# A change to a kernel

A Trainium2 kernel in raw Bass. Each change is traced through the code before it is run; then its result is given, and at the end why.

## The inputs

The reference program's inputs, by name, type and shape:

~~~text
L0_attn_X: float32 [8, 512, 128]
L0_attn_W_in: float32 [128, 4096]
L0_attn_b_in: float32 [4096]
L0_attn_W_out: float32 [1024, 128]
L0_attn_b_out: float32 [128]
L0_ffn_W1: float32 [8, 128, 512]
L0_ffn_b1: float32 [8, 512]
L0_ffn_W2: float32 [8, 512, 128]
L0_ffn_b2: float32 [8, 128]
L0_ffn_Wr: float32 [128, 8]
L0_ffn_br: float32 [8]
L1_attn_W_q: float32 [128, 128]
L1_attn_b_q: float32 [128]
L1_attn_W_k: float32 [128, 128]
L1_attn_b_k: float32 [128]
L1_attn_W_v: float32 [128, 128]
L1_attn_b_v: float32 [128]
L1_attn_W_o: float32 [128, 128]
L1_attn_b_o: float32 [128]
L1_ffn_w_router: float32 [128]
L1_ffn_w_block: float32 [128, 128]
~~~

## The kernel

This version passes the check below. Parts that the changes do not touch are left out, as marked.

~~~python
from contextlib import ExitStack
import numpy as np
import concourse.bass as bass
from concourse import mybir
ALU = mybir.AluOpType
ACT = mybir.ActivationFunctionType
AX = mybir.AxisListType
F32 = mybir.dt.float32
F32R = mybir.dt.float32r
P = 128
B, T, D = 8, 512, 128
NC = T // P
H0, E0 = 16, 64
PAIRS = H0 // 2
QUADS = H0 // 4
ATT_EPS = 1e-4
LN_EPS = 1e-5
NE, FF = 8, 512
NF = FF // P
TOP_K = 2
H1, E1 = 16, 8
LIN_EPS = 1e-6
KEEP = T * 3 // 4
NQ = B * QUADS
HR = 6
def build(nc, a, out):
    def scratch(name, shape):
        return nc.dram_tensor(name, shape, F32, kind="Internal").ap()
# ... lines 29 to 32 left out
    with ExitStack() as ctx:
        def both(name, shape):
            return ctx.enter_context(nc.sbuf_tensor(name, shape, F32))
        ident = both("ident", [P, P])
        b1, b2 = both("b1", [P, NE * NF]), both("b2", [P, NE])
# ... lines 38 to 47 left out
        build_rest(nc, ctx, a, ident, front, x1, rwd, out, first)
def product(nc, out, lhsT, rhs, start=True, stop=True):
    for i, (u, v) in enumerate(((0, 0), (1, 0), (0, 1))):
        m = nc.tensor.matmul(out, lhsT[u], rhs[v], start=start and i == 0, stop=stop and i == 2)
    return m
def build_attention(nc, ctx, a, ident, x1, dsum, drec):
    with ExitStack() as own:
        def sb(name, shape, dt=F32):
            return own.enter_context(nc.sbuf_tensor(name, shape, dt))
        def psum(name, shape):
            return own.enter_context(nc.psum_tensor(name, shape, F32))
        def sem(name):
            return ctx.enter_context(nc.semaphore(name))
# ... lines 61 to 137 left out
        N_IN = 5
        PERIODS = range(-1, NQ + 3)
        SLOTS = 4
# ... lines 141 to 173 left out
        def sync(sp):
            X = a["X"].rearrange("(b c p) d -> b p c d", c=NC, p=P)
            def load_x(tile, b, sem):
                sp.dma_start(tile[:, :, :], X[b]).then_inc(sem, 16)
# ... lines 178 to 181 left out
            W = a["W_qkg"].rearrange("p g i e -> p (g i e)")
# ... lines 183 to 205 left out
            def store_x1(b):
                sp.wait_ge(s_pj_free, use["out_t", b] + 1)
                sp.dma_start(x1[b], xc[:, :, :]).then_inc(s_x1_out, 16)
                sp.wait_ge(s_x1_out, 16 * (b + 1))
# ... lines 210 to 218 left out
            return normalizer, store_x1
        def gpsimd(pool):
            nc.gpsimd.memset(ones[:, :], 1.0).then_inc(s_ones, 1)
            nc.gpsimd.memset(head[:, :, :], 0.0).then_inc(s_ones, 1)
            pool.wait_ge(s_ones, 2)
            for v in range(2):
                nc.gpsimd.memset(head[64 * v:64 * v + 64, v, :], 1.0).then_inc(s_ones, 1)
            def squares(j, r):
                g = 2 * j + r
                pool.wait_ge(s_pj_free, use["p", j, 3 * r] + 1)
                if j >= 1:
                    pool.wait_ge(s_pj, use["q2", j - 1] + 1)
                nc.gpsimd.tensor_tensor(sqq[:, r, :], query[:, g % 3, :], query[:, g % 3, :], ALU.mult).then_inc(s_sq, 1)
                pool.wait_ge(s_pj_free, use["p", j, 3 * r + 1] + 1)
                if j >= 1:
                    pool.wait_ge(s_pj, use["k2", j - 1] + 1)
                nc.gpsimd.tensor_tensor(sqk[:, r, :], key[:, g % 3, :], key[:, g % 3, :], ALU.mult).then_inc(s_sq, 1)
            def add_chunks(j, u):
                n = 3 * (4 * j + u)
                pool.wait_ge(s_w, 4 * j + u + 1)
                if j >= 1:
                    pool.wait_ge(s_pj, use["sum", j - 1] + 1)
                nc.gpsimd.tensor_tensor(wsum[:, u, :], w[:, j % 2, u, 0, :], w[:, j % 2, u, 1, :], ALU.add).then_inc(s_added, 1)
                for c in (2, 3):
                    pool.wait_ge(s_added, n + c - 1)
                    nc.gpsimd.tensor_tensor(wsum[:, u, :], wsum[:, u, :], w[:, j % 2, u, c, :], ALU.add).then_inc(s_added, 1)
            def normalize(j):
                q = j % QUADS
                pool.wait_ge(s_bc, 32 * (j + 1))
                pool.wait_ge(s_gated, 2 * (j + 1))
                nc.gpsimd.tensor_tensor(hT[:, j % 2, :, :], hT[:, j % 2, :, :],
                                        gT[:, 2 * q:2 * q + 2, :], ALU.mult).then_inc(s_hT, 1)
            for j in PERIODS:
# ... lines 252 to 256 left out
                if j == -1:
                    for k, (source, hi, lo) in enumerate(weights_to_split()[1:]):
                        pool.wait_ge(s_rest_h, k + 1)
                        nc.gpsimd.tensor_tensor(lo, source, hi.bitcast(F32), ALU.subtract).then_inc(s_rest_l, 1)
                if 0 <= j - 1 < NQ:
                    for u in range(4):
                        add_chunks(j - 1, u)
        def tensor(pe):
            def bank(name):
                n = use[name]
                if n >= 3:
                    pe.wait_ge(s_pj_free, n - 2)
                return n % 3
# ... lines 270 to 276 left out
            def values(b, n):
                c, h = divmod(n, 2)
                if n == 0 and b == 0:
                    pe.wait_ge(s_rest_l, 2)
                product(nc, pj[:, bank(("v", b, n)), :], [x[:, b % 2, c * P:(c + 1) * P] for x in xs],
                        [v[:, h * T:(h + 1) * T] for v in wv]).then_inc(s_pj, 1)
# ... lines 283 to 328 left out
            def sums(j):
                n = bank(("sum", j))
                pe.wait_ge(s_added, 12 * (j + 1))
                for u in range(4):
                    m = nc.tensor.matmul(pj[32 * u:32 * u + 32, n, :], ones[:, :], wsum[:, u, :], start=True, stop=True)
                m.then_inc(s_pj, 1)
            def output(j):
                n = bank(("out", j))
                pe.wait_ge(s_hT, j + 1)
                for r in range(2):
                    m = nc.tensor.matmul(pj[:, n, :], wout[:, 2 * (j % QUADS) + r, :], hT[:, j % 2, r, :],
                                         start=(r == 0), stop=(r == 1))
                m.then_inc(s_pj, 1)
            def turn_output(b):
                n = bank(("out_t", b))
                pe.wait_ge(s_pj_free, use["out", QUADS * b + QUADS - 1] + 1)
                for c in range(NC):
                    m = nc.tensor.transpose(pj[:, n, c * P:(c + 1) * P], oT[:, c * P:(c + 1) * P], ident[:, :])
                m.then_inc(s_pj, 1)
            def step(j, k):
                b, q = divmod(j, QUADS)
                if 0 <= j < NQ:
                    distances(j, k)
                if j + 1 < NQ:
                    for i in ((Q0, K0), (Q1, K1), (G0,), (G1,))[k]:
                        projection(j + 1, i)
                if k == 0 and 0 <= j - 2 < NQ:
                    sums(j - 2)
                if k == 1 and q == 1 and b < B:
                    for n in range(4, 8):
                        values(b, n)
                if k == 1 and 0 <= j - 3 < NQ:
                    output(j - 3)
                if k == 2 and 0 <= j - 1 < NQ:
                    weighted_values(j - 1, 0)
                if k == 2 and q == 2 and b >= 1:
                    turn_output(b - 1)
                if k == 2 and q == 2 and b + 1 < B:
                    turn(b + 1)
                if k == 2 and j + 1 < NQ:
                    squared_lengths(j + 1, "q2", sqq)
                    squared_lengths(j + 1, "k2", sqk)
                if k == 3 and 0 <= j - 1 < NQ:
                    weighted_values(j - 1, 1)
                if k == 3 and q == 0 and b < B:
                    for n in range(4):
                        values(b, n)
# ... lines 376 to 384 left out
        def vector(dve):
            def bank(name):
                n = use[name]
                dve.wait_ge(s_pj, n + 1)
                return n % 3
            def norm_stats(b):
                dve.wait_ge(s_xa, 16 * (b + 1))
                layernorm_stats(nc, dve, xa, 0, stats, mv, b, s_stats, s_mv, holder[:, :])
            def norm_apply(b):
                layernorm_apply(nc, dve, xa, 0, xn, mv, std[:, :], rstd[:, :], b, s_std, s_rstd, s_xn)
            def turned(b):
                for h in range(2):
# ... lines 397 to 400 left out
                    nc.vector.tensor_tensor(xs[1][:, b % 2, half], pj[:, n, 0:T // 2], xs[0][:, b % 2, half].bitcast(F32),
                                            ALU.subtract).then_inc(s_pj_free, 1)
            def values(b, n):
                c, h = divmod(n, 2)
                cols = slice(h * T, (h + 1) * T)
                nc.vector.tensor_tensor(vt[:, c, cols], pj[:, bank(("v", b, n)), :], bv[:, cols], ALU.add).then_inc(s_pj_free, 1)
            def projection(j, i):
                q = j % QUADS
# ... lines 409 to 411 left out
                if part == 0:
                    nc.vector.tensor_scalar(query[:, s, :], source, bias, -2.0, ALU.add, ALU.mult).then_inc(s_pj_free, 1)
                elif part == 1:
                    nc.vector.tensor_scalar(key[:, s, :], source, bias, None, ALU.add).then_inc(s_pj_free, 1)
                else:
                    if j >= QUADS:
                        dve.wait_ge(s_hT, j - QUADS + 1)
                    nc.vector.tensor_scalar(gT[:, 2 * q + r, :], source, bias, None, ALU.add).then_inc(s_pj_free, 1)
            def row_factors():
                dve.wait_ge(s_ident, 16)
                nc.vector.tensor_reduce(row[:, :], ident[:, :].rearrange("p (u r) -> p r u", u=4)[:, 0:4, :],
                                        AX.X, ALU.add).then_inc(s_row, 1)
                dve.wait_ge(s_row, 1)
                nc.vector.tensor_tensor(row_one[:, :], row[:, 0:4:2], row[:, 1:4:2], ALU.subtract).then_inc(s_row, 1)
                nc.vector.tensor_tensor(row_any[:, :], row[:, 0:4:2], row[:, 1:4:2], ALU.add).then_inc(s_row, 1)
                nc.vector.tensor_scalar(row_q[:, 1:2], row[:, 1:2], 0.25, None, ALU.mult).then_inc(s_row, 1)
                dve.wait_ge(s_row, 3)
                nc.vector.tensor_scalar(row_q[:, 0:1], row_any[:, 0:1], 0.25, None, ALU.mult).then_inc(s_row, 1)
                dve.wait_ge(s_row, 5)
            rows = {"q2": (0, qrow, row_q[:, 0:1], row_one[:, 1:2], row_q[:, 1:2]),
                    "k2": (1, krow, row_any[:, 1:2], row_one[:, 0:1], row[:, 3:4])}
            def high_rows(j, name):
                h, out, factor, one, low = rows[name]
                nc.vector.tensor_scalar(high[:, h, :], pj[:, bank((name, j)), :], factor, one,
                                        ALU.mult, ALU.add).then_inc(s_high, 1)
            def all_rows(j, name):
                h, out, factor, one, low = rows[name]
# ... lines 439 to 441 left out
                nc.vector.scalar_tensor_tensor(out[:, j % 2, :], pj[:, use[name, j] % 3, :], low, high[:, h, :].bitcast(F32),
                                               ALU.mult, ALU.subtract).then_inc(s_pj_free, 1)
            def distances(j, k):
                s, r = j % 2, k // 2
# ... lines 446 to 452 left out
            def weighted_values(j, r):
                g = 2 * (j % QUADS) + r
                dve.wait_ge(s_av, 2 * j + r + 1)
                dve.wait_ge(s_pj_free, use["p", j, 3 * r + 2] + 1)
                nc.vector.tensor_tensor(gT[:, g, :], av[:, :], gT[:, g, :], ALU.mult).then_inc(s_gated, 1)
            def sums(j):
                if j >= 1:
                    dve.wait_ge(s_sum_out, 16 * j)
                nc.vector.tensor_scalar(srow[:, :], pj[:, bank(("sum", j)), :], ATT_EPS, None, ALU.add).then_inc(s_pj_free, 1)
            def reciprocals(j):
                dve.wait_ge(s_sum_in, 16 * (j + 1))
                nc.vector.reciprocal(srec[:, :], ssum[:, :]).then_inc(s_rec, 1)
            def output(j):
                n = bank(("out", j))
                if j % QUADS == 0:
                    nc.vector.tensor_scalar(oT[:, :], pj[:, n, :], bout[:, 0:1], None, ALU.add).then_inc(s_pj_free, 1)
                else:
                    dve.wait_ge(s_pj_free, use["out", j - 1] + 1)
                    nc.vector.tensor_tensor(oT[:, :], oT[:, :], pj[:, n, :], ALU.add).then_inc(s_pj_free, 1)
            def add_output(b):
                n = bank(("out_t", b))
                dve.wait_ge(s_xc, 16 * (b + 1))
                nc.vector.tensor_tensor(xc[:, :, :], xc[:, :, :], pj[:, n, :].rearrange("p (c d) -> p c d", c=NC),
                                        ALU.add).then_inc(s_pj_free, 1)
            def step(j, k):
                b, q = divmod(j, QUADS)
                if 0 <= j < NQ:
                    distances(j, k)
                if k == 3 and j + 1 < NQ:
                    high_rows(j + 1, "k2")
                    all_rows(j + 1, "k2")
                if j + 1 < NQ:
                    for i in ((Q0, K0), (Q1, K1), (G0,), (G1,))[k]:
                        projection(j + 1, i)
                if k == 0 and 0 <= j - 2 < NQ:
                    sums(j - 2)
                if k == 0 and q == 2 and b + 1 < B:
                    norm_apply(b + 1)
                if k == 1 and q == 1 and b < B:
                    for n in range(4, 8):
                        values(b, n)
                    if b + 1 < B:
                        norm_stats(b + 1)
                if k == 1 and 0 <= j - 3 < NQ:
                    output(j - 3)
                if k == 2 and 0 <= j - 1 < NQ:
                    weighted_values(j - 1, 0)
                if k == 2 and q == 2 and b >= 1:
                    add_output(b - 1)
                if k == 2 and 0 <= j - 2 < NQ:
                    reciprocals(j - 2)
                if k == 2 and q == 2 and b + 1 < B:
                    turned(b + 1)
                if k == 2 and j + 1 < NQ:
                    high_rows(j + 1, "q2")
                    all_rows(j + 1, "q2")
                if k == 3 and 0 <= j - 1 < NQ:
                    weighted_values(j - 1, 1)
                if k == 3 and q == 0 and b < B:
                    for n in range(4):
                        values(b, n)
# ... lines 514 to 517 left out
            dve.wait_ge(s_w_in, 16)
            nc.vector.tensor_copy(hi, source).then_inc(s_wsplit, 1)
            dve.wait_ge(s_wsplit, 1)
            nc.vector.tensor_tensor(lo, source, hi.bitcast(F32), ALU.subtract).then_inc(s_wsplit, 1)
            dve.wait_ge(s_in, 16 * N_IN)
            row_factors()
# ... lines 524 to 527 left out
        def scalar(act):
            def square_roots(j):
                for u in range(4):
                    r, v = divmod(u, 2)
                    act.wait_ge(s_d2, 8 * j + 4 * r + 4)
                    nc.scalar.activation(w[:, j % 2, u, :, :], w[:, j % 2, u, :, :], ACT.Sqrt).then_inc(s_sqrt, 1)
            def logarithm(j, u):
                act.wait_ge(s_sqrt, j * 4 + u + 1)
                nc.scalar.activation(w[:, j % 2, u, :, :], w[:, j % 2, u, :, :], ACT.Ln, bias=ATT_EPS).then_inc(s_ln, 1)
            def power(j, u):
                act.wait_ge(s_ln, j * 4 + u + 1)
                nc.scalar.activation(w[:, j % 2, u, :, :], w[:, j % 2, u, :, :], ACT.Exp, scale=-2.0).then_inc(s_w, 1)
# ... lines 540 to 551 left out
            act.wait_ge(s_rest_in, 32)
            for source, hi, lo in weights_to_split()[1:]:
                nc.scalar.copy(hi, source).then_inc(s_rest_h, 1)
            for j in range(NQ - 1):
                weights(j)
            return square_roots, logarithm, power
        signals = {"use": use, "pj_free": s_pj_free, "d2": s_d2, "added": s_added, "gated": s_gated, "x1_out": s_x1_out}
        return sync, gpsimd, tensor, vector, scalar, signals
def layernorm_stats(nc, dve, x, b, stats, mv, n, s_stats, s_mv, holder):
    nc.vector.memset(holder, 0.0)
# ... lines 562 to 567 left out
def layernorm_apply(nc, dve, x, b, xn, mv, std, rstd, n, s_std, s_rstd, s_xn):
    dve.wait_ge(s_std, n + 1)
    nc.vector.reciprocal(rstd, std).then_inc(s_rstd, 1)
    dve.wait_ge(s_rstd, n + 1)
    for c in range(NC):
        nc.vector.tensor_scalar(xn[:, c, :], chunk(x, b, c), mv[:, c, 0:1], rstd[:, c:c + 1],
                                ALU.subtract, ALU.mult).then_inc(s_xn, 1)
def root(nc, act, std, mv, n, s_mv, s_std):
    act.wait_ge(s_mv, NC * (n + 1))
    nc.scalar.activation(std, mv[:, :, 1], ACT.Sqrt, bias=LN_EPS).then_inc(s_std, 1)
def chunk(x, b, c):
    return x[:, bass.ds(b * NC + c, 1), :].rearrange("p o d -> p (o d)")
def build_rest(nc, ctx, a, ident, front, x1, rwd, out, first):
    att_sync, att_gpsimd, att_tensor, att_vector, att_scalar, att = first
    use = att["use"]
    holder, b1, b2, wr, br, etri, stats_f, mv_f, std_f, rstd_f, lg, pr, m4, i4, gt, eq, rank, rw = front
    with ExitStack() as own:
        def sb(name, shape, dt=F32):
            return own.enter_context(nc.sbuf_tensor(name, shape, dt))
        def psum(name, shape):
            return own.enter_context(nc.psum_tensor(name, shape, F32))
        w1 = sb("w1", [P, NE, FF])
        w2 = sb("w2", [P, NE * NF, D])
        hr = sb("hr", [P, HR, T])
        x_first = sb("x_first", [P, NC, D])
        rwT = sb("rwT", [NE, T])
        w1s = [sb("w1_h", [P, NE, FF], F32R), sb("w1_l", [P, NE, FF], F32R)]
        xs = [sb("xs_h", [P, 2, T], F32R), sb("xs_l", [P, 2, T], F32R)]
        xn_f = sb("xn_f", [P, NC, D])
        xT_f = sb("xT_f", [P, T])
        ye = sb("ye", [P, T])
        rb0 = sb("rb0", [P, NE, T])
        yT = sb("yT", [P, T])
        x = sb("x", [P, B * NC, D])
        rb1 = sb("rb1", [P, NE, T])
        rb = [rb0, rb1]
        wq = sb("wq", [P, D])
        bq = sb("bq", [P, 1])
        wkv = sb("wkv", [P, 2 * D])
        bkv = sb("bkv", [P, 2 * D])
        wo = sb("wo", [P, D])
        bo = sb("bo", [P, D])
        wrt = sb("wrt", [P, D])
        wblk = sb("wblk", [P, D])
        dec = sb("dec", [P, NC])
        hmask = sb("hmask", [P, D + H1])
        ttri = sb("ttri", [P, (2 * NC - 1) * P])
        stats_t = sb("stats_t", [P, NC, 6])
        mv_t = sb("mv_t", [P, NC, 2])
        std_t = sb("std_t", [P, NC])
        rstd_t = sb("rstd_t", [P, NC])
        xn_t = sb("xn_t", [P, NC, D])
        xT_t = sb("xT_t", [P, T])
        qT = sb("qT", [P, T])
        kv = sb("kv", [P, NC, 2 * D + 1])
        kvm = sb("kvm", [P, D + H1])
        den = sb("den", [P, NC, H1])
        rden = sb("rden", [P, NC, H1])
        o1 = sb("o1", [P, NC, D])
        o1T = sb("o1T", [P, T])
        prod = sb("prod", [P, NC, D])
        score = sb("score", [P, NC])
        scr = w1[:, :, :].rearrange("p (i c) t -> p i c t", i=2)
        above = sb("above", [P, 2, NC])
        keep = sb("keep", [P, 2, NC])
        gel, res = o1, prod
        z = psum("z", [P, 2, T])
        y = psum("y", [P, 2, T])
        tb = psum("tb", [P, 2, T])
        ta = psum("ta", [P, T])
        fa = psum("fa", [P, T])
        names = """in_x in_b2 in_rest_x in_last_x in_front in_tail ones2 w1s chain_f chain_t
                 stats_f mv_f std_f rstd_f xn_f turn_f xT_f logits exp rw rwT_ps rwT rwd rb xs z hr y ye ya yT_ps
                 stats_t mv_t std_t rstd_t xn_t turn_t xT_t qT_ps qT kv_ps kv kvm_ps kvm nd_ps o1 o1T_ps o1T y1_ps
                 score_col score_ps blk gel res out_dma""".split()
        S = {n: ctx.enter_context(nc.semaphore("r_" + n)) for n in names}
        in_w1 = [ctx.enter_context(nc.semaphore(f"s_in_w1_{e}")) for e in range(NE)]
        in_w2 = [ctx.enter_context(nc.semaphore(f"s_in_w2_{e}")) for e in range(NE)]
        NU = NE * NF
        AHEAD = 6
        front_loads = [
            (wr[:, :], a["Wr"]), (br[:, :], a["br"].partition_broadcast(P)),
            (etri[:, :, :], a["c_etri"]), (b1[:, :], a["b1"]),
        ]
        tail_loads = [
            (wq[:, :], a["W_q"]), (bq[:, :], a["b_q"].rearrange("(p o) -> p o", o=1)),
            (wkv[:, :], a["W_kv"]), (bkv[:, :], a["b_kv"].partition_broadcast(P)),
            (wo[:, :], a["W_o"]), (bo[:, :], a["b_o"].partition_broadcast(P)),
            (wrt[:, :], a["w_router"].partition_broadcast(P)), (wblk[:, :], a["w_block"]),
            (dec[:, :], a["c_dec"]), (hmask[:, :], a["c_hmask"]), (ttri[:, :], a["c_ttri"]),
        ]
        N_F = 13
        N_T = 13
        def over(t, n):
            t = t[tuple(slice(None) for _ in t.shape)]
            return t.unsqueeze(len(t.shape)).to_broadcast(list(t.shape) + [n])
        def every(t, n):
            t = t[tuple(slice(None) for _ in t.shape)]
            return t.unsqueeze(1).to_broadcast([t.shape[0], n] + list(t.shape[1:]))
        nat = "p (c d) -> p c d"
        def front_bank(f):
            return y[:, 1, :] if f == 0 else fa[:, :]
        block = ctx.enter_context(nc.Block())
        @block.sync
        def _(sp):
            normalizer, store_x1 = att_sync(sp)
            def load_experts(es):
                for e in es:
                    sp.dma_start(w1[:, e, :], a["W1"][e]).then_inc(in_w1[e], 16)
                    sp.dma_start(w2[:, e * NF:(e + 1) * NF, :], a["W2"][e].rearrange("(k p) d -> p k d", p=P)).then_inc(in_w2[e], 16)
            def spread_routing(f):
                sp.wait_ge(S["rwT"], f + 1)
                sp.dma_start(rwd[f % 2], rwT[:, :]).then_inc(S["rwd"], 16)
                sp.wait_ge(S["rwd"], 16 * (f + 1))
                if f == 0:
                    sp.wait_ge(att["added"], 12 * (NQ - 1))
                    sp.wait_ge(att["gated"], 2 * (NQ - 1))
                sp.dma_start(rb[f % 2][:, :, :], rwd[f % 2].partition_broadcast(P)).then_inc(S["rb"], 16)
            def store(t):
                sp.wait_ge(S["res"], t + 1)
                sp.dma_start(out[t].rearrange("(c p) d -> p c d", p=P), res[:, :, :]).then_inc(S["out_dma"], 16)
            sp.wait_ge(att["pj_free"], use["p", NQ - 1, 5] + 1)
            sp.dma_start(x_first[:, :, :], x1[0]).then_inc(S["in_x"], 16)
            for dst, src in front_loads:
                sp.dma_start(dst, src).then_inc(S["in_front"], 16)
            load_experts(range(0, 4))
            normalizer(NQ - 3)
            load_experts(range(4, NE))
            sp.dma_start(b2[:, :], a["b2"].rearrange("e d -> d e"), allow_slow_non_contiguous=True).then_inc(S["in_b2"], 16)
            normalizer(NQ - 2)
            spread_routing(0)
            sp.wait_ge(att["added"], 12 * NQ)
            sp.wait_ge(att["gated"], 2 * NQ)
            sp.dma_start(x[:, 0:(B - 1) * NC, :].rearrange("p (b c) d -> p b c d", c=NC),
                         x1[0:B - 1].rearrange("b p c d -> p b c d")).then_inc(S["in_rest_x"], 16)
            normalizer(NQ - 1)
            store_x1(B - 1)
            sp.dma_start(x[:, (B - 1) * NC:, :], x1[B - 1]).then_inc(S["in_last_x"], 16)
            for dst, src in tail_loads:
                sp.dma_start(dst, src).then_inc(S["in_tail"], 16)
            spread_routing(1)
            spread_routing(2)
            for t in range(B):
                store(t)
                if t + 3 < B:
                    spread_routing(t + 3)
            sp.wait_ge(S["out_dma"], 16 * B)
        @block.gpsimd
        def _(pool):
            att_gpsimd(pool)
            pool.wait_ge(att["x1_out"], 16 * B)
            nc.gpsimd.memset(kv[:, :, 2 * D:2 * D + 1], 1.0).then_inc(S["ones2"], 1)
        @block.scalar
        def _(act):
            def root_f(f):
                root(nc, act, std_f[:, :], mv_f, f, S["mv_f"], S["std_f"])
            def turned_f(f):
                act.wait_ge(S["turn_f"], f + 1)
                nc.scalar.copy(xT_f[:, :], front_bank(f)).then_inc(S["xT_f"], 1)
            def exponential(f):
                act.wait_ge(S["chain_f"], N_F * f + 3)
                nc.scalar.activation(pr[:, :, :], lg[:, :, :], ACT.Exp).then_inc(S["exp"], 1)
            def turned_routing(f):
                act.wait_ge(S["rwT_ps"], f + 1)
                if f >= 1:
                    act.wait_ge(S["rwd"], 16 * f)
                nc.scalar.copy(rwT[:, :], front_bank(f)[0:NE, :]).then_inc(S["rwT"], 1)
            def root_t(t, n):
                root(nc, act, std_t[:, :], mv_t, 2 * t + n, S["mv_t"], S["std_t"])
            def turned_t(t, n):
                act.wait_ge(S["turn_t"], 2 * t + n + 1)
                nc.scalar.copy(xT_t[:, :], ta[:, :]).then_inc(S["xT_t"], 1)
            def relu_q(t):
                act.wait_ge(S["qT_ps"], t + 1)
                nc.scalar.activation(qT[:, :], ta[:, :], ACT.Relu, bias=bq[:, 0:1]).then_inc(S["qT"], 1)
            def turned_o1(t):
                act.wait_ge(S["o1T_ps"], t + 1)
                nc.scalar.copy(o1T[:, :], ta[:, :]).then_inc(S["o1T"], 1)
            def gelu(t):
                act.wait_ge(S["blk"], t + 1)
                nc.scalar.activation(gel[:, :, :], tb[:, 0, :].rearrange(nat, c=NC), ACT.Gelu_apprx_tanh).then_inc(S["gel"], 1)
            def hidden(n):
                act.wait_ge(S["z"], n + 1)
                nc.scalar.activation(hr[:, n % HR, :], z[:, n % 2, :], ACT.Relu, bias=b1[:, n % NU:n % NU + 1]).then_inc(S["hr"], 1)
            def step(b, k):
                t, u, f = b - 1, b - 2, b + 1
                if 0 <= u < B:
                    if k == 3:
                        turned_t(u, 1)
                    if k == 6:
                        gelu(u)
                if 0 <= t < B:
                    if k == 11:
                        root_t(t, 0)
                    if k == 16:
                        turned_t(t, 0)
                    if k == 19:
                        relu_q(t)
                    if k == 26:
                        turned_o1(t)
                    if k == 31:
                        root_t(t, 1)
                if (b, k) == (0, 2):
                    turned_routing(0)
                if f < B:
                    if k == 17:
                        root_f(f)
                    if k == 20:
                        turned_f(f)
                    if k == 23:
                        exponential(f)
                    if k == 30:
                        turned_routing(f)
                if b < B:
                    hidden(b * NU + k)
            square_roots, logarithm, power = att_scalar(act)
            square_roots(NQ - 1)
# ... lines 785 to 787 left out
            for u in range(4):
# ... lines 789 to 792 left out
                power(NQ - 1, u)
            act.wait_ge(S["in_front"], 16 * len(front_loads))
            for b in range(B + 2):
                if b == 1:
                    act.wait_ge(S["in_tail"], 16 * len(tail_loads))
                for k in range(NU):
                    step(b, k)
        @block.tensor
        def _(pe):
            def turn_f(f):
                pe.wait_ge(S["xn_f"], NC * (f + 1))
                if f == 0:
                    pe.wait_ge(att["d2"], 8 * NQ)
                if f == 1:
                    pe.wait_ge(att["gated"], 2 * NQ)
                if f >= 2:
                    pe.wait_ge(S["chain_t"], N_T * (f - 2) + 1)
                for c in range(NC):
                    m = nc.tensor.transpose(front_bank(f)[:, c * P:(c + 1) * P], xn_f[:, c, :], ident[:, :])
                m.then_inc(S["turn_f"], 1)
            def logits(f):
                pe.wait_ge(S["xT_f"], f + 1)
                for c in range(NC):
                    m = nc.tensor.matmul(front_bank(f)[:, c * NE:(c + 1) * NE], xT_f[:, c * P:(c + 1) * P], wr[:, :],
                                         start=(c == 0), stop=True, skip_group_check=True)
                m.then_inc(S["logits"], 1)
            def turn_routing(f):
                pe.wait_ge(S["rw"], f + 1)
                for c in range(NC):
                    m = nc.tensor.transpose(front_bank(f)[0:NE, c * P:(c + 1) * P], rw[:, c, :], ident[:, :])
                m.then_inc(S["rwT_ps"], 1)
            def turn_sum(t):
                pe.wait_ge(S["ya"], (NE - 1) * (t + 1))
                pe.wait_ge(S["rwT"], min(t + 2, B))
                for c in range(NC):
                    m = nc.tensor.transpose(fa[:, c * P:(c + 1) * P], yT[:, c * P:(c + 1) * P], ident[:, :])
                m.then_inc(S["yT_ps"], 1)
            def turn_t(t, n):
                pe.wait_ge(S["xn_t"], NC * (2 * t + n + 1))
                for c in range(NC):
                    m = nc.tensor.transpose(ta[:, c * P:(c + 1) * P], xn_t[:, c, :], ident[:, :])
                m.then_inc(S["turn_t"], 1)
            def qkv(t):
                if t >= 1:
                    pe.wait_ge(S["chain_t"], N_T * t)
                pe.wait_ge(S["xT_t"], 2 * t + 1)
                nc.tensor.matmul(ta[:, :], wq[:, :], xT_t[:, :], start=True, stop=True).then_inc(S["qT_ps"], 1)
                for c in range(NC):
                    m = nc.tensor.matmul(tb[:, c // 2, (c % 2) * 2 * D:(c % 2 + 1) * 2 * D], xT_t[:, c * P:(c + 1) * P],
                                         wkv[:, :], start=(c % 2 == 0), stop=True, skip_group_check=True)
                m.then_inc(S["kv_ps"], 1)
            def keys_values(t):
                pe.wait_ge(S["kv"], t + 1)
                pe.wait_ge(S["qT"], t + 1)
                for c in range(NC):
                    m = nc.tensor.matmul(ta[:, 0:D + 1], kv[:, c, 0:D], kv[:, c, D:2 * D + 1], start=(c == 0), stop=(c == NC - 1))
                m.then_inc(S["kvm_ps"], 1)
            def numerators(t):
                pe.wait_ge(S["kvm"], t + 1)
                for c in range(NC):
                    m = nc.tensor.matmul(tb[:, c // 2, (c % 2) * 2 * D:(c % 2) * 2 * D + D + H1], qT[:, c * P:(c + 1) * P],
                                         kvm[:, :], start=(c % 2 == 0), stop=True, skip_group_check=True)
                m.then_inc(S["nd_ps"], 1)
            def turn_o1(t):
                pe.wait_ge(S["o1"], t + 1)
                for c in range(NC):
                    m = nc.tensor.transpose(ta[:, c * P:(c + 1) * P], o1[:, c, :], ident[:, :])
                m.then_inc(S["o1T_ps"], 1)
            def linear_output(t):
                pe.wait_ge(S["o1T"], t + 1)
                for c in range(NC):
                    m = nc.tensor.matmul(tb[:, 0, c * P:(c + 1) * P], o1T[:, c * P:(c + 1) * P], wo[:, :],
                                         start=(c == 0), stop=True, skip_group_check=True)
                m.then_inc(S["y1_ps"], 1)
            def scores(t):
                pe.wait_ge(S["score_col"], t + 1)
                for c in range(NC):
                    m = nc.tensor.transpose(tb[:, 1, c * P:(c + 1) * P], score[:, c:c + 1].to_broadcast([P, P]), ident[:, :])
                m.then_inc(S["score_ps"], 1)
            def processed(t):
                pe.wait_ge(S["xT_t"], 2 * t + 2)
                for c in range(NC):
                    m = nc.tensor.matmul(tb[:, 0, c * P:(c + 1) * P], xT_t[:, c * P:(c + 1) * P], wblk[:, :],
                                         start=(c == 0), stop=True, skip_group_check=True)
                m.then_inc(S["blk"], 1)
            def hidden(n):
                b, k = n // NU, n % NU
                if k == 0:
                    pe.wait_ge(S["xs"], 2 * b + 2)
                if n >= 2:
                    pe.wait_ge(S["hr"], n - 1)
                if b == 0 and k % NF == 0:
                    pe.wait_ge(S["w1s"], 2 * (k // NF) + 2)
                product(nc, z[:, n % 2, :], [w[:, k // NF, (k % NF) * P:(k % NF + 1) * P] for w in w1s],
                        [v[:, b % 2, :] for v in xs]).then_inc(S["z"], 1)
            def expert(n):
                b, k, g, i = n // NU, n % NU, n // NF, n % NF
                if i == 0 and g >= 2:
                    pe.wait_ge(S["ye"], g - 1)
                if b == 0 and i == 0:
                    pe.wait_ge(in_w2[g], 16)
                if n == NF:
                    pe.wait_ge(S["rwT"], 1)
                pe.wait_ge(S["hr"], n + 1)
                m = nc.tensor.matmul(y[:, g % 2, :], w2[:, k, :], hr[:, n % HR, :], start=(i == 0), stop=(i == NF - 1))
                if i == NF - 1:
                    m.then_inc(S["y"], 1)
            def step(b, k):
                t, u, f = b - 1, b - 2, b + 1
                if 0 <= u < B:
                    if k == 0:
                        processed(u)
                if 0 <= t < B:
                    if k == 3:
                        turn_sum(t)
                    if k == 10:
                        turn_t(t, 0)
                    if k == 13:
                        qkv(t)
                    if k == 16:
                        keys_values(t)
                    if k == 18:
                        numerators(t)
                    if k == 20:
                        turn_o1(t)
                    if k == 23:
                        linear_output(t)
                    if k == 29:
                        turn_t(t, 1)
                        scores(t)
                if f < B:
                    if k == 14:
                        turn_f(f)
                    if k == 17:
                        logits(f)
                    if k == 24:
                        turn_routing(f)
                if (b, k) == (0, 0):
                    sums(NQ - 1)
                if (b, k) == (0, 2):
                    output(NQ - 2)
                if (b, k) == (0, 14):
                    output(NQ - 1)
                if (b, k) == (0, 16):
                    turn_output(B - 1)
                if b < B:
                    n = b * NU + k
                    expert(n)
                    if n + AHEAD < B * NU:
                        hidden(n + AHEAD)
            weighted_values, sums, output, turn_output = att_tensor(pe)
            sums(NQ - 2)
            output(NQ - 3)
            pe.wait_ge(S["in_front"], 16 * len(front_loads))
            turn_f(0)
            logits(0)
# ... lines 949 to 954 left out
            for b in range(B + 2):
                if b == 1:
                    pe.wait_ge(S["in_tail"], 16 * len(tail_loads))
                for k in range(NU):
                    step(b, k)
        @block.vector
        def _(dve):
            V = nc.vector
            place = {}
            def link(chain, per_batch, b, ins):
                place[chain] = place.get(chain, 0) % per_batch + 1
                ins.then_inc(S[chain], 1)
                dve.wait_ge(S[chain], per_batch * b + place[chain])
            def front_stats(f):
                if f == 1:
                    dve.wait_ge(S["in_rest_x"], 16)
                if f == B - 1:
                    dve.wait_ge(S["in_last_x"], 16)
                source, i = (x, f) if f else (x_first, 0)
                layernorm_stats(nc, dve, source, i, stats_f, mv_f, f, S["stats_f"], S["mv_f"], holder[:, :])
            def front_norm(f):
                source, i = (x, f) if f else (x_first, 0)
                layernorm_apply(nc, dve, source, i, xn_f, mv_f, std_f[:, :], rstd_f[:, :], f, S["std_f"], S["rstd_f"], S["xn_f"])
            def lf(f, ins):
                link("chain_f", N_F, f, ins)
            def lt(t, ins):
                link("chain_t", N_T, t, ins)
            def softmax_start(f):
                dve.wait_ge(S["logits"], f + 1)
                lf(f, V.tensor_tensor(lg[:, :, :], front_bank(f)[:, 0:NC * NE].rearrange("p (c e) -> p c e", c=NC),
                                      every(br, NC), ALU.add))
                lf(f, V.tensor_reduce(m4[:, :], lg[:, :, :], AX.X, ALU.max))
                lf(f, V.tensor_tensor(lg[:, :, :], lg[:, :, :], over(m4, NE), ALU.subtract))
            def softmax_end(f):
                dve.wait_ge(S["exp"], f + 1)
                lf(f, V.tensor_reduce(m4[:, :], pr[:, :, :], AX.X, ALU.add))
                lf(f, V.reciprocal(i4[:, :], m4[:, :]))
                lf(f, V.tensor_tensor(pr[:, :, :], pr[:, :, :], over(i4, NE), ALU.mult))
# ... lines 993 to 999 left out
            def routing(f):
                lf(f, V.tensor_reduce(rank[:, :, :], gt[:, :, :, :], AX.X, ALU.add))
                lf(f, V.scalar_tensor_tensor(rw[:, :, :], rank[:, :, :], float(TOP_K), pr[:, :, :], ALU.is_lt, ALU.mult))
                lf(f, V.tensor_reduce(m4[:, :], rw[:, :, :], AX.X, ALU.add))
                lf(f, V.reciprocal(i4[:, :], m4[:, :]))
                V.tensor_tensor(rw[:, :, :], rw[:, :, :], over(i4, NE), ALU.mult).then_inc(S["rw"], 1)
            def hand_over(f):
                dve.wait_ge(S["xT_f"], f + 1)
                V.tensor_copy(xs[0][:, f % 2, :], xT_f[:, :]).then_inc(S["xs"], 1)
                dve.wait_ge(S["xs"], 2 * f + 1)
                V.tensor_tensor(xs[1][:, f % 2, :], xT_f[:, :], xs[0][:, f % 2, :].bitcast(F32), ALU.subtract).then_inc(S["xs"], 1)
            def add_experts(t):
                dve.wait_ge(S["yT_ps"], t + 1)
                xc = x[:, t * NC:(t + 1) * NC, :]
                lt(t, V.tensor_tensor(xc, xc, fa[:, :].rearrange(nat, c=NC), ALU.add))
            def tail_stats(t, n):
                layernorm_stats(nc, dve, x, t, stats_t, mv_t, 2 * t + n, S["stats_t"], S["mv_t"], holder[:, :])
            def tail_norm(t, n):
                layernorm_apply(nc, dve, x, t, xn_t, mv_t, std_t[:, :], rstd_t[:, :], 2 * t + n,
                                S["std_t"], S["rstd_t"], S["xn_t"])
            def add_kv_bias(t):
                dve.wait_ge(S["kv_ps"], t + 1)
                lt(t, V.tensor_tensor(kv[:, :, 0:2 * D], tb[:, :, :].rearrange("p g (c d) -> p (g c) d", c=2),
                                      every(bkv, NC), ALU.add))
            def decayed_keys(t):
                V.scalar_tensor_tensor(kv[:, :, 0:D], kv[:, :, 0:D], 0.0, over(dec, D), ALU.max, ALU.mult).then_inc(S["kv"], 1)
            def mask_heads(t):
                dve.wait_ge(S["kvm_ps"], t + 1)
                V.tensor_tensor(kvm[:, 0:D], ta[:, 0:D], hmask[:, 0:D], ALU.mult)
                V.tensor_scalar(kvm[:, D:D + H1], hmask[:, D:D + H1], ta[:, D:D + 1], None, ALU.mult).then_inc(S["kvm"], 1)
            nd = tb[:, :, :].rearrange("p g (c d) -> p (g c) d", c=2)
            def denominators(t):
                dve.wait_ge(S["nd_ps"], t + 1)
                lt(t, V.tensor_tensor(den[:, :, :], nd[:, :, D:D + H1], over(dec, H1), ALU.mult))
                lt(t, V.tensor_scalar(den[:, :, :], den[:, :, :], LIN_EPS, None, ALU.add))
                lt(t, V.reciprocal(rden[:, :, :], den[:, :, :]))
                lt(t, V.tensor_tensor(rden[:, :, :], rden[:, :, :], over(dec, H1), ALU.mult))
            def divide(t):
                V.tensor_tensor(o1[:, :, :].rearrange("p c (h e) -> p c h e", e=E1),
                                nd[:, :, 0:D].rearrange("p c (h e) -> p c h e", e=E1), over(rden, E1), ALU.mult).then_inc(S["o1"], 1)
            def add_linear(t):
                xc = x[:, t * NC:(t + 1) * NC, :]
                dve.wait_ge(S["y1_ps"], t + 1)
                if t >= 1:
                    dve.wait_ge(S["out_dma"], 16 * t)
                lt(t, V.tensor_tensor(prod[:, :, :], tb[:, 0, :].rearrange(nat, c=NC), every(bo, NC), ALU.add))
                lt(t, V.tensor_tensor(xc, xc, prod[:, :, :], ALU.add))
            def token_scores(t):
                dve.wait_ge(S["xn_t"], NC * (2 * t + 2))
                lt(t, V.tensor_tensor(prod[:, :, :], xn_t[:, :, :], every(wrt, NC), ALU.mult))
                V.tensor_reduce(score[:, :], prod[:, :, :], AX.X, ALU.add).then_inc(S["score_col"], 1)
            def token_ranks(t, c):
                dve.wait_ge(S["score_ps"], t + 1)
                V.tensor_scalar(scr[:, 0, c, :], tb[:, 1, :], score[:, c:c + 1], None, ALU.is_gt, ALU.add, accum_out=above[:, 0, c:c + 1])
                ins = V.scalar_tensor_tensor(scr[:, 1, c, :], tb[:, 1, :], score[:, c:c + 1],
                                             ttri[:, (NC - 1 - c) * P:(2 * NC - 1 - c) * P], ALU.is_equal, ALU.mult,
                                             accum_out=above[:, 1, c:c + 1])
                if c == NC - 1:
                    lt(t, ins)
            def kept(t):
                lt(t, V.tensor_tensor(above[:, 0, :], above[:, 0, :], above[:, 1, :], ALU.add))
                V.tensor_scalar(keep[:, 0, :], above[:, 0, :], float(KEEP), None, ALU.is_lt)
                lt(t, V.tensor_scalar(keep[:, 1, :], above[:, 0, :], float(KEEP), None, ALU.is_ge))
            def result_others(t):
                for c in range(NC):
                    ins = V.scalar_tensor_tensor(res[:, c, :], xn_t[:, c, :], keep[:, 1, c:c + 1], chunk(x, t, c), ALU.mult, ALU.add)
                lt(t, ins)
            def result_kept(t):
                dve.wait_ge(S["gel"], t + 1)
                for c in range(NC):
                    ins = V.scalar_tensor_tensor(res[:, c, :], gel[:, c, :], keep[:, 0, c:c + 1], res[:, c, :], ALU.mult, ALU.add)
                ins.then_inc(S["res"], 1)
            def split_w1(e):
                dve.wait_ge(in_w1[e], 16)
                V.tensor_copy(w1s[0][:, e, :], w1[:, e, :]).then_inc(S["w1s"], 1)
                dve.wait_ge(S["w1s"], 2 * e + 1)
                V.tensor_tensor(w1s[1][:, e, :], w1[:, e, :], w1s[0][:, e, :].bitcast(F32), ALU.subtract).then_inc(S["w1s"], 1)
            def weigh(g):
                b, e = g // NE, g % NE
                dve.wait_ge(S["y"], g + 1)
                if e == 0:
                    dve.wait_ge(S["rb"], 16 * (b + 1))
                    if b >= 1:
                        dve.wait_ge(S["yT_ps"], b)
                elif g >= 2:
                    dve.wait_ge(S["ya"], (NE - 1) * b + e - 1)
                V.scalar_tensor_tensor(yT[:, :] if e == 0 else ye[:, :], y[:, g % 2, :], b2[:, e:e + 1],
                                       rb[b % 2][:, e, :], ALU.add, ALU.mult).then_inc(S["ye"], 1)
            def add_weighed(g):
                b, e = g // NE, g % NE
                if e:
                    dve.wait_ge(S["ye"], g + 1)
                    V.tensor_tensor(yT[:, :], yT[:, :], ye[:, :], ALU.add).then_inc(S["ya"], 1)
            def step(b, k):
                t, u, f = b - 1, b - 2, b + 1
                n = b * NU + k
                if k % NF == 1 and 0 <= n // NF - 2 < B * NE:
                    weigh(n // NF - 2)
                if k % NF == 2 and 0 <= n // NF - 2 < B * NE:
                    add_weighed(n // NF - 2)
                if 0 <= u < B:
                    if 2 <= k < 2 + NC:
# ... lines 1102 to 1134 left out
                    if k == 22:
                        softmax_start(f)
                    if k == 24:
                        softmax_end(f)
                    if k == 25:
                        expert_ranks(f)
                    if k == 26:
                        routing(f)
                if (b, k) == (0, 5):
                    sums(NQ - 1)
                if (b, k) == (0, 6):
                    output(NQ - 2)
                if (b, k) == (0, 8):
                    dve.wait_ge(S["in_b2"], 16)
                    dve.wait_ge(att["added"], 12 * NQ)
                if (b, k) == (0, 9):
                    reciprocals(NQ - 1)
                if (b, k) == (0, 19):
                    output(NQ - 1)
                if (b, k) == (0, 21):
                    add_output(B - 1)
            att_step, weighted_values, sums, reciprocals, output, add_output = att_vector(dve)
            att_step(NQ - 1, 0)
            dve.wait_ge(S["in_x"], 16)
            front_stats(0)
            for k in range(1, 4):
                att_step(NQ - 1, k)
            sums(NQ - 2)
            output(NQ - 3)
            dve.wait_ge(att["added"], 12 * (NQ - 1))
            front_norm(0)
            split_w1(0)
            dve.wait_ge(S["turn_f"], 1)
            V.tensor_copy(xT_f[:, :], front_bank(0)).then_inc(S["xT_f"], 1)
            hand_over(0)
            dve.wait_ge(S["in_front"], 16 * len(front_loads))
            softmax_start(0)
            reciprocals(NQ - 2)
            for e in range(1, 4):
                split_w1(e)
            weighted_values(NQ - 1, 0)
            softmax_end(0)
            expert_ranks(0)
# ... lines 1178 to 1181 left out
            for b in range(B + 2):
                if b == 1:
                    dve.wait_ge(S["in_tail"], 16 * len(tail_loads))
                    dve.wait_ge(S["ones2"], 1)
                for k in range(NU):
                    step(b, k)
def constants():
# ... lines 1189 to 1193 left out
    head = np.arange(D) // E1
    hmask = np.concatenate([head[:, None] == head[None, :], head[:, None] == np.arange(H1)[None, :]], 1).astype(f)
    e = np.arange(NE)
    etri = np.broadcast_to((e[None, :] < e[:, None]).astype(f), (P, NE, NE)).copy()
# ... lines 1198 to 1201 left out
def kernel(**inputs):
# ... lines 1203 to 1225 left out
    a = {k: nc.dram_tensor(f"in_{k}", v.shape, F32, kind="ExternalInput").ap() for k, v in arrays.items()}
    out = nc.dram_tensor("out", (B, T, D), F32, kind="ExternalOutput").ap()
# ... lines 1228 to 1231 left out
~~~

## The check

Each version is built for the chip and then run in the instruction-level simulator with its race detector on. The run must end, and the outputs must be finite and agree with the reference within bounds. A version can fail by a data race, a semaphore race, a deadlock, NaN or inf, wrong values, a read of memory that it has not written, or a refusal by the build. The simulator fills memory that was never written with NaN and refuses most reads of bytes that still belong to an earlier tile.

## Change 1, to the kernel above

~~~diff
--- before.py
+++ after.py
@@ -586,7 +586,10 @@
             return own.enter_context(nc.sbuf_tensor(name, shape, dt))
         def psum(name, shape):
             return own.enter_context(nc.psum_tensor(name, shape, F32))
-        w1 = sb("w1", [P, NE, FF])
+        with ExitStack() as until_split:
+            w1 = until_split.enter_context(nc.sbuf_tensor("w1", [P, NE, FF], F32))
+        w2_l = sb("w2_l", [P, NE * (NF - 1), D], F32R)
+        scr = sb("scr", [P, 2, T])
         w2 = sb("w2", [P, NE * NF, D])
         hr = sb("hr", [P, HR, T])
         x_first = sb("x_first", [P, NC, D])
@@ -627,16 +630,18 @@
         o1T = sb("o1T", [P, T])
         prod = sb("prod", [P, NC, D])
         score = sb("score", [P, NC])
-        scr = w1[:, :, :].rearrange("p (i c) t -> p i c t", i=2)
         above = sb("above", [P, 2, NC])
         keep = sb("keep", [P, 2, NC])
+        w2s = [sb("w2_h", [P, NE * (NF - 1), D], F32R), w2_l]
+        HP = 5
+        hrs = [sb("hr_h", [P, HP, T], F32R), sb("hr_l", [P, HP, T], F32R)]
         gel, res = o1, prod
         z = psum("z", [P, 2, T])
         y = psum("y", [P, 2, T])
         tb = psum("tb", [P, 2, T])
         ta = psum("ta", [P, T])
         fa = psum("fa", [P, T])
-        names = """in_x in_b2 in_rest_x in_last_x in_front in_tail ones2 w1s chain_f chain_t
+        names = """w2s lo in_x in_b2 in_rest_x in_last_x in_front in_tail ones2 w1s chain_f chain_t
                  stats_f mv_f std_f rstd_f xn_f turn_f xT_f logits exp rw rwT_ps rwT rwd rb xs z hr y ye ya yT_ps
                  stats_t mv_t std_t rstd_t xn_t turn_t xT_t qT_ps qT kv_ps kv kvm_ps kvm nd_ps o1 o1T_ps o1T y1_ps
                  score_col score_ps blk gel res out_dma""".split()
@@ -664,6 +669,10 @@
         def every(t, n):
             t = t[tuple(slice(None) for _ in t.shape)]
             return t.unsqueeze(1).to_broadcast([t.shape[0], n] + list(t.shape[1:]))
+        def in_parts(n):
+            return n >= NU and n % NF > 0
+        def part(n):
+            return n // NF * (NF - 1) + n % NF - 1
         nat = "p (c d) -> p c d"
         def front_bank(f):
             return y[:, 1, :] if f == 0 else fa[:, :]
@@ -717,6 +726,11 @@
             att_gpsimd(pool)
             pool.wait_ge(att["x1_out"], 16 * B)
             nc.gpsimd.memset(kv[:, :, 2 * D:2 * D + 1], 1.0).then_inc(S["ones2"], 1)
+            for n in range(NU, B * NU):
+                if in_parts(n):
+                    pool.wait_ge(S["hr"], n + 1)
+                    nc.gpsimd.tensor_tensor(hrs[1][:, part(n) % HP, :], hr[:, n % HR, :],
+                                            hrs[0][:, part(n) % HP, :].bitcast(F32), ALU.subtract).then_inc(S["lo"], 1)
         @block.scalar
         def _(act):
             def root_f(f):
@@ -748,6 +762,9 @@
                 nc.scalar.activation(gel[:, :, :], tb[:, 0, :].rearrange(nat, c=NC), ACT.Gelu_apprx_tanh).then_inc(S["gel"], 1)
             def hidden(n):
                 act.wait_ge(S["z"], n + 1)
+                if in_parts(n):
+                    nc.scalar.activation(hrs[0][:, part(n) % HP, :], z[:, n % 2, :], ACT.Relu,
+                                         bias=b1[:, n % NU:n % NU + 1])
                 nc.scalar.activation(hr[:, n % HR, :], z[:, n % 2, :], ACT.Relu, bias=b1[:, n % NU:n % NU + 1]).then_inc(S["hr"], 1)
             def step(b, k):
                 t, u, f = b - 1, b - 2, b + 1
@@ -894,7 +911,14 @@
                 if n == NF:
                     pe.wait_ge(S["rwT"], 1)
                 pe.wait_ge(S["hr"], n + 1)
-                m = nc.tensor.matmul(y[:, g % 2, :], w2[:, k, :], hr[:, n % HR, :], start=(i == 0), stop=(i == NF - 1))
+                if in_parts(n):
+                    if b == 1 and i == 1:
+                        pe.wait_ge(S["w2s"], 2 * (NF - 1) * (k // NF + 1))
+                    pe.wait_ge(S["lo"], part(n) - part(NU + 1) + 1)
+                    m = product(nc, y[:, g % 2, :], [w[:, part(k), :] for w in w2s],
+                                [v[:, part(n) % HP, :] for v in hrs], start=False, stop=(i == NF - 1))
+                else:
+                    m = nc.tensor.matmul(y[:, g % 2, :], w2[:, k, :], hr[:, n % HR, :], start=(i == 0), stop=(i == NF - 1))
                 if i == NF - 1:
                     m.then_inc(S["y"], 1)
             def step(b, k):
@@ -1050,8 +1074,8 @@
                 V.tensor_reduce(score[:, :], prod[:, :, :], AX.X, ALU.add).then_inc(S["score_col"], 1)
             def token_ranks(t, c):
                 dve.wait_ge(S["score_ps"], t + 1)
-                V.tensor_scalar(scr[:, 0, c, :], tb[:, 1, :], score[:, c:c + 1], None, ALU.is_gt, ALU.add, accum_out=above[:, 0, c:c + 1])
-                ins = V.scalar_tensor_tensor(scr[:, 1, c, :], tb[:, 1, :], score[:, c:c + 1],
+                V.tensor_scalar(scr[:, 0, :], tb[:, 1, :], score[:, c:c + 1], None, ALU.is_gt, ALU.add, accum_out=above[:, 0, c:c + 1])
+                ins = V.scalar_tensor_tensor(scr[:, 1, :], tb[:, 1, :], score[:, c:c + 1],
                                              ttri[:, (NC - 1 - c) * P:(2 * NC - 1 - c) * P], ALU.is_equal, ALU.mult,
                                              accum_out=above[:, 1, c:c + 1])
                 if c == NC - 1:
@@ -1074,6 +1098,13 @@
                 V.tensor_copy(w1s[0][:, e, :], w1[:, e, :]).then_inc(S["w1s"], 1)
                 dve.wait_ge(S["w1s"], 2 * e + 1)
                 V.tensor_tensor(w1s[1][:, e, :], w1[:, e, :], w1s[0][:, e, :].bitcast(F32), ALU.subtract).then_inc(S["w1s"], 1)
+            def split_w2(e):
+                parts = slice((NF - 1) * e, (NF - 1) * (e + 1))
+                source = w2[:, NF * e + 1:NF * (e + 1), :]
+                V.tensor_copy(w2s[0][:, parts, :], source).then_inc(S["w2s"], NF - 1)
+                dve.wait_ge(S["w2s"], (NF - 1) * (2 * e + 1))
+                V.tensor_tensor(w2s[1][:, parts, :], source, w2s[0][:, parts, :].bitcast(F32),
+                                ALU.subtract).then_inc(S["w2s"], NF - 1)
             def weigh(g):
                 b, e = g // NE, g % NE
                 dve.wait_ge(S["y"], g + 1)
@@ -1153,6 +1184,11 @@
                     output(NQ - 1)
                 if (b, k) == (0, 21):
                     add_output(B - 1)
+                if 25 <= n < 25 + NE:
+                    if n == 25:
+                        dve.wait_ge(att["x1_out"], 16 * B)
+                    dve.wait_ge(in_w2[n - 25], 16)
+                    split_w2(n - 25)
             att_step, weighted_values, sums, reciprocals, output, add_output = att_vector(dve)
             att_step(NQ - 1, 0)
             dve.wait_ge(S["in_x"], 16)
~~~

### Trace

1. The diff, hunk by hunk.
- Hunk 1: `w1` (16 KiB per partition) is freed at once. `w2_l` [128,24,128] F32R (12288 B) and `scr` [128,2,512] (4096 B) are allocated next, together exactly 16384 B.
- Hunk 2: the old `scr` view of `w1` goes. New tensors are `w2_h` (12288 B), `hr_h` and `hr_l` ([128,5,512], 10240 B each), with HP = 5. New semaphores are `w2s` and `lo`.
- Hunk 3: `in_parts(n)` is n ≥ 32 and n % 4 > 0; `part(n)` = 3·(n//4) + n%4 − 1.
- Hunk 4: a GpSimd loop writes `hrs[1]` from `hr` and `hrs[0]`, waits on `hr`, increments `lo`.
- Hunk 5: a second Relu on ScalarE writes `hrs[0]`, with no increment.
- Hunk 6: TensorE `expert` uses `product` on `w2s`, `hrs` into `y`, waiting on `w2s` and `lo`.
- Hunk 7: `token_ranks` writes `scr[:, 0, :]` and `scr[:, 1, :]` for every c.
- Hunks 8, 9: `split_w2` on VectorE at n = 25..32.

2. Space. Growth is 12288 + 2·10240 = 32768 B, if `w2_l` and `scr` take the bytes of `w1`. Earlier `own` tensors in KiB: w1 16, w2 16, hr 12, x_first 2, rwT 2, w1s 32, xs 8, xn_f 2, xT_f 2, ye 2, rb0 16, yT 2, x 16, rb1 16 = 144. Then wq 0.5, wkv 1, bkv 1, wo, bo, wrt, wblk 2, hmask 0.56, ttri 3.5, xn_t 2, xT_t 2, qT 2, kv 4.02, kvm 0.56, den and rden 0.5, o1, o1T, prod 6, small ones 0.3: about 26. Total about 170, after the change 202 KiB. The Trainium skill, SBUF page, gives about 208 KiB usable. The `both` tensors are partly left out: ident 0.5 and b1, b2 0.16 are printed, the front ones are not. The total cannot be formed in bytes; a refusal for space is possible and not shown.

3. Counts on `w2s`. `split_w2(e)` adds 3 after the copy and waits for 3(2e+1): 3, 9, ..., 45. It adds 3 more after the subtraction. TensorE waits `2 * (NF - 1) * (k // NF + 1)` at b = 1, i = 1: 6 for k = 1, 48 for k = 29. These match the value after each subtraction. `part(k)` for k = 1..31 spans 0..23, and `split_w2` maps `w2[:, 4e+1:4e+4]` to slots 3e..3e+2. The indices agree.

4. Can the new waits deadlock? `expert(33)` needs `split_w2(0)` (vector n = 25); `expert(61)` needs `split_w2(7)` (vector n = 32). Vector n = 33 runs `weigh(6)`, which needs only `expert(27)`. `att["x1_out"] ≥ 128` comes from `store_x1(B-1)`, which needs `add_output(B-1)` at vector (0,21), before n = 25. No cycle appears.

5. Counts on `lo`. `part(33)` = 24, so `expert(33)` waits 1, `expert(35)` waits 3, `expert(37)` waits 27−24+1 = 4, `expert(255)` waits 191−24+1 = 168 = 7·24. GpSimd increments once per such n, in order. The count is exact.

6. Who writes `hrs[0]` before its reads? The unsignalled Relu precedes the signalled one on ScalarE, and GpSimd waits `S["hr"] ≥ n+1`. The Trainium skill, PSUM page, calls the ScalarE queue strict FIFO, which speaks of issue order. The passing code has the same form in `mask_heads`, but that alone closes nothing; this order is likely and not proved.

7. Slot reuse of `hrs` against TensorE reads. TensorE order: step m runs `expert(m)` then `hidden(m+6)`. ScalarE `hidden(n)` waits `S["z"] ≥ n+1`, so it follows `expert(n−6)` and all matmuls before, which complete in program order per the TensorE page. The previous user of slot `part(n) % 5` is part(n)−5:
- n = 4g+1: part 3g−5 = 3(g−2)+1, index 4g−6 = n−7.
- n = 4g+2: part 3(g−2)+2, index n−7.
- n = 4g+3: part 3(g−1), index 4g−3 = n−6.
All are ≤ n−6. Check with n = 39: part 29, slot 4, earlier user part 24, n = 33. `expert(33)` precedes `hidden(39)`. That `expert` also waited on `lo`, so the GpSimd reads of `hrs[0]` and of `hr[:, n % 6]` (earlier user n−6) are over. The reuse is closed by `act.wait_ge(S["z"], n + 1)`.

8. PSUM flags. i = 0 keeps the plain matmul with `start=True`; i = 1..3 accumulate with `start=False`, `stop` on the last product of i = 3. Bank `y[:, g % 2]` has one group open. No fault.

9. `w2_l` on the bytes of `w1`. Readers of `w1` are `split_w1(e)` on VectorE; only e = 0..3 are printed, and the calls for 4..7 are left out. TensorE `hidden(28)` at step 22 waits `S["w1s"] ≥ 16`, and vector `weigh(4)` at n = 25 needs `expert(19)` only. Each `split_w2` waits on `w2s` after its own copy before writing `w2_l`, behind all earlier VectorE work if the left-out calls stand before n = 25. `w1` is loaded by DMA under its own name and read under it before `w2_l` is first written. The suspicion stays small.

10. `w2_h`, `hr_h`, `hr_l` lie at the end of the allocation, on bytes that attention tensors may have held. `split_w2` waits `att["x1_out"] ≥ 16 * B`; GpSimd has the same wait. ScalarE writes `hr_h` first at n = 33, after `z ≥ 34`, so after `expert(27)` and TensorE's `turn_output(B-1)` at (0,16). It has no wait on `x1_out`, so the store from `xc` is ordered with it only if the bytes differ; the attention layout is left out.

11. The shared `scr`. Before, `scr[:, 0, c, :]` and `scr[:, 1, c, :]` were rows c and 4+c of `w1`, distinct for every c. Now, for c = 0..3, `V.tensor_scalar(scr[:, 0, :], ...)` writes the same 2 KiB four times per batch, and the second instruction writes `scr[:, 1, :]` four times. Only `if c == NC - 1: lt(t, ins)` increments and waits. What stands between c = 0 and c = 1 (vector k = 2, 3 for u = 0, n = 66, 67)? `dve.wait_ge(S["score_ps"], t + 1)` is already met and names TensorE. `add_weighed(14)` at n = 66 comes before `token_ranks` in the step. k = 3 has no `weigh`. The c = 0 writes carry no semaphore, so no wait can name them until a later VectorE increment. The t and f work at k = 2, 3 is left out; the TensorE schedule starts `turn_sum` at k = 3 and front work at k = 14, so a self-wait there is not evident. The Trainium skill, VectorE page, says the drain between DVE instructions is no visibility fence, measured for read-after-write; it does not say how write-after-write behaves. The old code kept these targets apart, and `weigh` waits on `ya` before overwriting `ye` on the same engine. The printed lines leave two same-engine writes to `scr[:, 0, :]` unordered.

12. Weighing. A space refusal (step 2) would come first but cannot be shown; the visible sum is under the limit by about 5 KiB and the reuse of `w1` fits exactly. Steps 9 and 10 rest on unseen lines. Step 11 arises on every schedule at n = 67, though the data in `scr` is never read and a same-engine write pair may be accepted in queue order, which would let the version pass. The forecast is a data race on `scr`.

Verdict before the run: it fails with a data race (chance of passing: 40 in 100).

### Result

The version failed with a data race.

~~~text
RaceCondition: Single-core race (core 0)
WRITE(scr) without proper synchronization with prior op WRITE(scr) which is DVE instruction #1169, but this WRITE is only synchronized with DVE instructions through #1167.
Prior Instruction I-12961 : DVE TensorScalarPtr wait:S[r_score_ps]>=1 out=[dt.float32@scr_set:[[1024, 128], [1, 512]], dt.float32@above_set:[[8, 128], [1, 1]]] in=[dt.float32@tb_set+512:[[1024, 128], [1, 512]], dt.float32@score_set:[[4, 128], [1, 1]]] op0=AluOpType.is_gt reverse0=False op1=AluOpType.add reverse1=False apply_transpose=False is_tensor_scalar_addr=False is_scalar_tensor_tensor=False is_tensor_tensor_scan=False negate_second_output=False 
Current Instruction I-12964 : DVE TensorScalarPtr wait:S[r_score_ps]>=1 out=[dt.float32@scr_set:[[1024, 128], [1, 512]], dt.float32@above_set+1:[[8, 128], [1, 1]]] in=[dt.float32@tb_set+512:[[1024, 128], [1, 512]], dt.float32@score_set+1:[[4, 128], [1, 1]]] op0=AluOpType.is_gt reverse0=False op1=AluOpType.add reverse1=False apply_transpose=False is_tensor_scalar_addr=False is_scalar_tensor_tensor=False is_tensor_tensor_scan=False negate_second_output=False 
~~~

## Trying a fix

Step 11 found this. Prior #1169 (I-12961, `above_set`) is c = 0's `V.tensor_scalar` and I-12964 (`above_set+1`) is c = 1's, synchronized only through #1167. `scr[:, 1, :]` has the same slip. Each chunk needs a counted completion before the next; keeping one slot spares space.

~~~diff
--- before.py
+++ after.py
@@ -642,5 +642,5 @@
         ta = psum("ta", [P, T])
         fa = psum("fa", [P, T])
-        names = """w2s lo in_x in_b2 in_rest_x in_last_x in_front in_tail ones2 w1s chain_f chain_t
+        names = """scr_free w2s lo in_x in_b2 in_rest_x in_last_x in_front in_tail ones2 w1s chain_f chain_t
                  stats_f mv_f std_f rstd_f xn_f turn_f xT_f logits exp rw rwT_ps rwT rwd rb xs z hr y ye ya yT_ps
                  stats_t mv_t std_t rstd_t xn_t turn_t xT_t qT_ps qT kv_ps kv kvm_ps kvm nd_ps o1 o1T_ps o1T y1_ps
@@ -1075,4 +1075,6 @@
             def token_ranks(t, c):
                 dve.wait_ge(S["score_ps"], t + 1)
+                if c:
+                    dve.wait_ge(S["scr_free"], (NC - 1) * t + c)
                 V.tensor_scalar(scr[:, 0, :], tb[:, 1, :], score[:, c:c + 1], None, ALU.is_gt, ALU.add, accum_out=above[:, 0, c:c + 1])
                 ins = V.scalar_tensor_tensor(scr[:, 1, :], tb[:, 1, :], score[:, c:c + 1],
@@ -1081,4 +1083,6 @@
                 if c == NC - 1:
                     lt(t, ins)
+                else:
+                    ins.then_inc(S["scr_free"], 1)
             def kept(t):
                 lt(t, V.tensor_tensor(above[:, 0, :], above[:, 0, :], above[:, 1, :], ALU.add))
~~~

The second instruction of chunks 0 to 2 increments `scr_free`, and chunks 1 to 3 wait for 3t + 1 to 3t + 3, which covers both writes of the chunk before. Between batches the existing `lt` wait orders chunk 3 before the next chunk 0. `N_T` and SBUF space stay unchanged; one semaphore is added. A fault hidden later in the schedule, or values moved by the split product, remains the main risk, and it looks small. Chance of passing: 88 in 100.

The patched version passed the check.

The run confirms that the counted waits on `scr_free` satisfy the detector for both slots of `scr`, and that no later fault was hidden; the patched version was not run on a chip. The patch cures the fault with real ordering from each chunk to the next, leaving the change whole. It takes one more semaphore. The calls of `token_ranks` stand in left-out lines, so the order of the chunks on which the counts rest is borne out by the run and not by the printed code.

## Why change 1 failed

The race message supplies the rule for VectorE: a second write to the same bytes needs a wait or an explicit drain that covers the first, even with both writes on that engine. Before the change, `scr[:, 0, c, :]` and `scr[:, 1, c, :]` were eight distinct rows of `w1`. The printed lines never read `scr`, and the columns of `above` differ per c, so the write order cannot alter an output; likely only the checker objects (chip not run).

The trace in hindsight. Step 11 decided it and named the pair reported. Step 10 is false where it says that the store from `xc` is ordered with ScalarE's first `hr_h` write only if the bytes differ: at b = 1 ScalarE waits for `S["in_tail"]`, and sync issues those loads only after `store_x1(B - 1)` has waited for `s_x1_out`, so the write at n = 33 follows the store.

The race message shows that the build accepted the space doubted in step 2, and that the detector does not accept this VectorE write pair in queue order, the doubt of step 12. The patched version adds only `scr_free`, its increments and its waits, so the doubts of steps 6, 9 and 10 raise no failure in the simulator; on a chip they were not run. Steps 2, 9, 10 and the part of step 11 on other work at k = 2, 3 rested on left-out lines.

To carry over. When a change folds per-iteration scratch slices into one slice, as for the unread main output of an `accum_out` instruction, check that before the next write on the same engine there is an explicit drain or a wait that covers the write before, through its own increment or that of a later compute instruction of that engine. If the new increments go to a semaphore that is already counted per batch, recount its constant; if they go to a new one, count its increments per batch.
